# A change to a kernel

A Trainium2 kernel in raw Bass. Each change is traced through the code before it is run; then its result is given, and at the end why.

## The inputs

From the reference program:

~~~python
kernel_name = 'mk_conv_preact_d2_conv_nchw256_r2_e0f8a0'
~~~

The reference program's inputs, by name, type and shape:

~~~text
x: float32 [4, 128, 32, 32]
L0_conv_w_off: float32 [27, 128, 3, 3]
L0_conv_b_off: float32 [27]
L0_conv_weight: float32 [128, 128, 3, 3]
L0_conv_bias: float32 [128]
L0_conv_gamma: float32 [128]
L0_conv_beta: float32 [128]
L1_conv_w1: float32 [128, 128, 3, 3]
L1_conv_gamma1: float32 [128]
L1_conv_beta1: float32 [128]
L1_conv_w2: float32 [128, 128, 3, 3]
L1_conv_gamma2: float32 [128]
L1_conv_beta2: float32 [128]
~~~

## The kernel

This version passes the check below. Parts that the changes do not touch are left out, as marked.

~~~python
from contextlib import ExitStack
import concourse.bass as bass
from concourse import mybir
F32 = mybir.dt.float32
F32R = mybir.dt.float32r
I32 = mybir.dt.int32
ALU = mybir.AluOpType
ACT = mybir.ActivationFunctionType
AX = mybir.AxisListType
B, C, H, W = 4, 128, 32, 32
P = 128
K = 3
TAPS = K * K
HW = H * W
OFFC = 3 * TAPS
GRP = 32
EPS = 1e-5
BIG = 512
# ... lines 19 to 32 left out
WROWS = 8
WGRPS = H // WROWS
SPECULATED = 3
RING = 2
ROWS = H + 2
PW = W + 2
# ... lines 39 to 41 left out
def build(nc, x, w_off, b_off, wd, bias, gamma, beta, w1, g1, be1, w2, g2, be2, out):
# ... lines 43 to 47 left out
    with ExitStack() as ctx:
        def sb(name, shape, dt=F32, of=None):
            return (of or ctx).enter_context(nc.sbuf_tensor(name, shape, dt))
        def sem(name):
            return ctx.enter_context(nc.semaphore(name))
        GN0, GN8, GN1, BN1, BN2 = range(5)
        xs = sb("xs", [P, B, HW])
        xb = sb("xb", [P, B, HW])
        xhi = sb("xhi", [P, RING * ROWS, PW], F32R)
        xlo = sb("xlo", [P, RING * ROWS, PW], F32R)
# ... lines 58 to 60 left out
        q1 = sb("q1", [P, TAPS, P], F32R)
        with ExitStack() as own:
            wscr = sb("wscr", [P, C * TAPS], F32, own)
        q2 = sb("q2", [P, TAPS, P], F32R)
# ... lines 65 to 70 left out
        zpad = sb("zpad", [K * W, 2 * P])
        ident = sb("ident", [P, P])
        g32 = sb("g32", [P, P])
        g16 = sb("g16", [P, P])
# ... lines 75 to 80 stand in the diff
        coli = sb("coli", [P, K * WC], I32)
        rowi = sb("rowi", [P, WR], I32)
        ctab = sb("ctab", [P, K, WC])
        rtab = sb("rtab", [P, WR])
# ... lines 85 to 89 left out
        st = sb("st", [P, 5, 2 * B, 6])
        mv = sb("mv", [P, 5, B, 2])
        nsm = sb("nsm", [P, 5, 10, B])
# ... lines 93 to 120 left out
        r1 = sb("r1", [P, B, HW])
        PS = ctx.enter_context(nc.psum_tensor("PS", [P, 2 * B, BIG], F32))
# ... lines 123 to 127 left out
        Q_PS = PS[:, 2, P:P + K * P]
        FZ_PS = [PS[:, m, 0:P] for m in range(2)]
        FO_PS = [PS[:, 2 + m, 0:P] for m in range(2)]
        x_in = [sem(f"x_in{b}") for b in range(B)]
        woff_in, wd_in, w1_in, w2_in, vec_in, boff_in = (
            sem(n) for n in ("woff_in", "wd_in", "w1_in", "w2_in", "vec_in", "boff_in"))
        gps, consts, dch, pads, zeroed, tabs, tab_ok = (
            sem(n) for n in ("gps", "consts", "dch", "pads", "zeroed", "tabs", "tab_ok"))
        gn_in, gn_mean, gn_dev, gn_msq, gn_var, gn_std, gn_ok = (
            sem(n) for n in ("gn_in", "gn_mean", "gn_dev", "gn_msq", "gn_var", "gn_std", "gn_ok"))
        xhi_ok, xlo_ok, xn_ok = sem("xhi_ok"), sem("xlo_ok"), sem("xn_ok")
        xt_mm, xthi_ok, xtlo_ok, zpad_out = sem("xt_mm"), sem("xthi_ok"), sem("xtlo_ok"), sem("zpad_out")
        xt_out = [sem(f"xt_out{b}") for b in range(B)]
        patch_in = [sem(f"patch_in{i}") for i in range(PATCHES)]
        woff_t, woff_hi, woff_ok = sem("woff_t"), sem("woff_hi"), sem("woff_ok")
        wd_t, wd_hi, wd_ok = sem("wd_t"), sem("wd_hi"), sem("wd_ok")
        off_mm, off_tail, off_sum, off_t = (sem(n) for n in ("off_mm", "off_tail", "off_sum", "off_t"))
        rep_in = [sem(f"rep_in{b}") for b in range(B)]
        mask_ok, far_in, far_t, far_ok = (sem(n) for n in ("mask_ok", "far_in", "far_t", "far_ok"))
        hat_d, hat_a, hat_ok, rowm_ok, vt_ok = (sem(n) for n in ("hat_d", "hat_a", "hat_ok", "rowm_ok", "vt_ok"))
        s_mm, shi_ok, slo_ok = sem("s_mm"), sem("shi_ok"), sem("slo_ok")
        v_mm, vhi_ok, vlo_ok = sem("v_mm"), sem("vhi_ok"), sem("vlo_ok")
        o_mm, y_ok, y_done = sem("o_mm"), sem("y_ok"), sem("y_done")
        tern_fold, tern_ex, tern_in, tern_tr, tern_rd, tern_bc, tern_th, tern_c, tern_b, tern_ok = (
            sem(n) for n in ("tern_fold", "tern_ex", "tern_in", "tern_tr", "tern_rd", "tern_bc", "tern_th",
                             "tern_c", "tern_b", "tern_ok"))
        q_t, q_ok = sem("q_t"), sem("q_ok")
        f_om, f_pos, f_xn, f_xl, f_xw, f_zmm, f_z, f_v, f_s, f_mm, f_y, f_any = (
# ... lines 156 to 167 stand in the diff
        IN_LOOP = [(n, b) for b in range(B - 1) for n in (GN8, GN1) if (n, b) != (GN1, B - 2)]
        def images(n, b):
            return slice(b, B if n == GN0 and b else b + 1)
        def group_sums(n, b):
            at = images(n, b)
            if n == GN0:
                return PS[:, 6, at], PS[:, 6, B + at.start:B + at.stop]
            bank, col = (2, P) if (n, b) in IN_LOOP else (7, 0)
            col += 4 * (2 * b + (n == GN1))
            return PS[:, bank, col:col + 1], PS[:, bank, col + 2:col + 3]
        def scale_of(n, b):
            return nsm[:, n, 8, b:b + 1]
        def shift_of(n, b):
            return nsm[:, n, 9, b:b + 1]
        def inner(img, b):
            r = b % RING * ROWS + 1
            return img[:, r:r + H, 1:1 + W]
        def plain(b):
            return xb[:, b, :]
        def chunk(m, n):
            return m[:, n // 2, (n % 2) * BIG:(n % 2 + 1) * BIG]
        def ychunk(n):
            return plain(n // 2)[:, (n % 2) * BIG:(n % 2 + 1) * BIG]
        def chunk_rows(img, n):
            r = n // 2 % RING * ROWS + 1 + (n % 2) * (H // 2)
            return img[:, r:r + H // 2, 1:1 + W]
        def square(a):
            return a.rearrange("p (h w) -> p h w", w=W)
# ... lines 196 to 227 left out
        PARTS = ((0, 4), (4, TAPS))
# ... lines 229 to 242 left out
        def _(sp):
            for b in range(B):
                sp.dma_start(xs[:, b, :], x_v[:, b, :]).then_inc(x_in[b], 16)
# ... lines 246 to 280 left out
                store_pixels(b)
                replicate(b)
            for n in range(PATCHES, CHUNKS):
# ... lines 284 to 290 stand in the diff
        @block.gpsimd
        def _(pool):
            g = nc.gpsimd
# ... lines 294 to 308 left out
            for img in (xhi, xlo):
                m = img[:, :, :].bitcast(F32)
                by_image = m.rearrange("p (b r) w -> p b r w", b=RING)
# ... lines 312 to 322 left out
            for i, arrived in enumerate((w1_in, w2_in)):
                pool.wait_ge(arrived, 16)
                n = C * TAPS
                for level in range(FOLDS):
                    src = wraw[i] if level == 0 else fold[i]
                    n //= 2
                    g.tensor_tensor(fold[i][:, 0:n], src[:, 0:n], src[:, n:2 * n], ALU.add).then_inc(tern_fold, 1)
                    pool.wait_ge(tern_fold, FOLDS * i + level + 1)
            def distances(n):
# ... lines 332 to 337 left out
                g.tensor_tensor(hat_rows(n).rearrange("p (y x r) -> p y x r", y=K, x=K),
                                om_at(n, 0).unsqueeze(3).to_broadcast([P, K, K, WR]),
                                rtab[:, :].unsqueeze(1).unsqueeze(1).to_broadcast([P, K, K, WR]), ALU.subtract).then_inc(hat_d, 1)
                g.tensor_tensor(hat_cols(n).rearrange("p (y x j) -> p y x j", y=K, x=K),
                                om_at(n, TAPS).unsqueeze(3).to_broadcast([P, K, K, WC]),
                                ctab[:, :, :].unsqueeze(1).to_broadcast([P, K, K, WC]), ALU.subtract).then_inc(hat_d, 1)
            def outer(n):
# ... lines 345 to 350 left out
                g.tensor_tensor(rowm[:, n % 2, :, :].rearrange("p (y x) r -> p y x r", y=K),
                                hat_rows(n).rearrange("p (y x r) -> p y x r", y=K, x=K),
                                om_at(n, 2 * TAPS).unsqueeze(3).to_broadcast([P, K, K, WR]), ALU.mult).then_inc(rowm_ok, 1)
# ... lines 354 to 356 left out
                g.tensor_tensor(vt[:, n % 2, :, :].rearrange("p t (r j) -> p t r j", r=WR),
                                rowm[:, n % 2, :, :].unsqueeze(3).to_broadcast([P, TAPS, WR, WC]),
                                hat_cols(n).rearrange("p (t j) -> p t j", t=TAPS).unsqueeze(2)
                                .to_broadcast([P, TAPS, WR, WC]), ALU.mult).then_inc(vt_ok, 1)
            def add_y(b, h):
                pool.wait_ge(y_norm, b + 1)
                g.tensor_tensor(chunk(xs, 2 * b + h), chunk(xs, 2 * b + h), ychunk(2 * b + h), ALU.add).then_inc(x1_ok, 1)
            for n in range(-5, CHUNKS):
                if 0 <= n + 3 < CHUNKS:
                    outer(n + 3)
                if n + 5 < CHUNKS:
# ... lines 368 to 381 stand in the diff
            pe.wait_ge(consts, 3)
            pe.wait_ge(woff_in, 16)
            v = woff_raw[:, :].rearrange("o (c k) -> o k c", k=TAPS)
            for k in range(TAPS):
                last = t.transpose(PS[:, 0, k * OFFC:(k + 1) * OFFC], v[:, k, :], ident[0:OFFC, 0:OFFC])
            last.then_inc(woff_t, 1)
            def turn_deformable(m):
# ... lines 389 to 391 left out
                for k in range(K * m, K * m + K):
                    last = t.transpose(PS[:, 1 + m, (k % K) * P:(k % K + 1) * P], v[:, k, :], ident[:, :])
                last.then_inc(wd_t, 1)
            def group_mean(n, b):
                pe.wait_ge(gn_in, order(n, b) + 1)
                t.matmul(group_sums(n, b)[0], (g16 if n == GN8 else g32)[:, :], mv[:, n, images(n, b), 0],
                         start=True, stop=True).then_inc(gn_mean, 1)
            def group_square(n, b):
                pe.wait_ge(gn_dev, order(n, b) + 1)
                t.matmul(group_sums(n, b)[1], (g16 if n == GN8 else g32)[:, :], nsm[:, n, 1, images(n, b)],
                         start=True, stop=True).then_inc(gn_msq, 1)
            group_mean(GN0, 0)
            group_square(GN0, 0)
# ... lines 405 to 444 left out
            def sample(n, u):
# ... lines 446 to 454 left out
                hi, lo = (m[:, n % 2, :].rearrange("k (t q w) -> k q t w", t=TAPS, q=4) for m in (shi, slo))
# ... lines 456 to 462 left out
            def combine(b, k, piece):
# ... lines 464 to 469 left out
                for tap in PIECES[piece]:
                    ky, kx = K - 1 - tap // K, tap % K
                    s = (WROWS * k + ky) % 16
                    hi, lo = (m[:, s:s + WROWS, tap, :] for m in (vhi, vlo))
# ... lines 474 to 478 left out
            def far_turn():
                pe.wait_ge(far_in, 1)
                t.transpose(PS[0:1, 2, P:P + GRP], far[:, B:B + 1], ident[0:GRP, 0:GRP]).then_inc(far_t, 1)
# ... lines 482 to 496 left out
            def beside(n):
# ... lines 498 to 509 left out
                for b in range(B - 1):
                    for m, first in ((GN8, CH * (b + 1) + 3), (GN1, CH * (b + 2) + 1)):
# ... lines 512 to 514 left out
                        if (m, b) in IN_LOOP and n == first + 1:
                            group_square(m, b)
                            return gn_var, order(m, b) + 1
# ... lines 518 to 537 left out
            def conv_part(q, b, h, part, done):
                src, ready = ((xhi, xhi_ok), (xlo, xlo_ok))[part] if done is c1_mm else ((xhi, r1hi_ok), (xlo, r1lo_ok))[part]
                pe.wait_ge(ready, B + b + 1 if done is c1_mm else 2 * b + h + 1 + (h == 0))
                for k in range(TAPS):
                    r = b % RING * ROWS + h * (H // 2) + k // K
                    last = t.matmul(PS[:, 2 * b + h, :], q[:, k, :], src[:, r:r + H // 2, k % K:k % K + W],
# ... lines 544 to 549 stand in the diff
            near = pe.value_load(fari[0:1, 0:1], min_val=0, max_val=1)
            with pe.If(near == 1):
                for n in range(SPECULATED, CHUNKS):
                    slot(n)
                conv_part(q1, 0, 0, 0, c1_mm)
                for piece in range(1, len(PIECES)):
# ... lines 556 to 561 stand in the diff
                pe.wait_ge(vt_ok, SPECULATED + 4)
                n = SPECULATED - 1 + PATCHES
                pe.wait_ge(patch_in[n % PATCHES], patches_through(n))
                pe.sem_inc(v_mm, B * PAIRS - pairs_through(SPECULATED - 1))
# ... lines 566 to 586 left out
                for n, b in IN_LOOP:
                    group_mean(n, b)
                    group_square(n, b)
                pe.wait_ge(gn_var, order(*IN_LOOP[-1]) + 1)
                for step in range(2):
                    tern_sums(step)
                for i in range(2 * K):
                    turn_ternary(i)
# ... lines 595 to 615 stand in the diff
            act.dma_start(woff_raw[:, :], w_off.rearrange(flat)).then_inc(woff_in, 16)
            act.dma_start(wd_raw[:, :], wd.rearrange(flat)).then_inc(wd_in, 16)
# ... lines 618 to 630 stand in the diff
                    act.wait_ge(off_mm if n == GN0 else c1_mm, 2 * (b - RING) + 2)
                a.activation(inner(xhi, b), square(xs[:, b, :]), ACT.Identity, bias=shift_of(n, b),
                             scale=scale_of(n, b)).then_inc(xhi_ok, 1)
            def whole(n, b):
                a.activation(plain(b), xs[:, b, :], ACT.Identity, bias=shift_of(n, b),
                             scale=scale_of(n, b)).then_inc(xn_ok, 1)
            def normalise_y(b):
                act.wait_ge(gn_ok, order(GN8, b) + 1)
                a.activation(plain(b), plain(b), ACT.Identity, bias=shift_of(GN8, b),
                             scale=scale_of(GN8, b)).then_inc(y_norm, 1)
# ... lines 641 to 654 left out
            def hats(n):
# ... lines 656 to 659 left out
                a.activation(v, v, ACT.Relu, scale=-1.0, bias=1.0).then_inc(hat_ok, 1)
            def weights_hi(n, part):
# ... lines 662 to 664 left out
                lo, hi = (P * tap for tap in PARTS[part])
                a.activation(shi[:, n % 2, lo:hi], S_PS[:, lo:hi], ACT.Copy).then_inc(shi_ok, 1)
# ... lines 667 to 673 left out
            def output(b, k):
# ... lines 675 to 677 left out
                a.activation(plain(b)[:, k * WROWS * W:(k + 1) * WROWS * W], O_PS, ACT.Identity, bias=v_bias).then_inc(y_ok, 1)
            def centre_weights(i):
                act.wait_ge(tern_th, 1)
                a.activation(wraw[i][:, :], wraw[i][:, :], ACT.Identity, bias=tw[:, 36 + i:37 + i]).then_inc(tern_c, 1)
            def copy_weights(i):
                act.wait_ge(q_t, i + 1)
                a.activation((q1, q2)[i // K][:, i % K * K:i % K * K + K, :],
                             Q_PS.rearrange("p (k o) -> p k o", k=K), ACT.Copy).then_inc(q_ok, 1)
            def beside(n):
                for b in range(B - 1):
                    if n == CH * (b + 1) + 5:
                        root(GN8, b)
                    if n == CH * (b + 1) + 6:
                        normalise_y(b)
                    if b < B - 2 and n == CH * (b + 2) + 3:
                        root(GN1, b)
                    if b < B - 2 and n == CH * (b + 2) + 4:
                        heads(GN1, b)
                    if b < B - 2 and n == CH * (b + 2) + 5:
                        whole(GN1, b)
                if n in (TERN + 7, TERN + 8):
                    centre_weights(n - TERN - 7)
            def slot(n):
# ... lines 701 to 707 left out
                    copy_weights(TURNS.index(n))
                if n >= 0:
                    sampled_hi(n, 1)
                if n + 2 < CHUNKS:
# ... lines 712 to 717 stand in the diff
            for m in range(K):
                act.wait_ge(wd_t, m + 1)
                a.activation(wdhi[:, K * m:K * m + K, :], PS[:, 1 + m, 0:K * P].rearrange("p (k o) -> p k o", k=K),
                             ACT.Copy).then_inc(wd_hi, 1)
            root(GN0, 1)
            heads(GN0, 1)
            whole(GN0, 1)
            for b in range(2, B):
                for h in range(2):
                    tail(2 * b - 4 + h)
                heads(GN0, b)
                whole(GN0, b)
# ... lines 730 to 742 left out
            a.activation(warm[:, :], warm[:, :], ACT.Sqrt)
# ... lines 744 to 747 left out
            with act.If(near == 1):
                for n in range(SPECULATED, CHUNKS):
                    slot(n)
# ... lines 751 to 756 stand in the diff
                act.wait_ge(o_mm, PIECES_SPECULATED + 1)
                act.sem_inc(hat_ok, CHUNKS - SPECULATED - 4)
                act.wait_ge(shi_ok, 2 * SPECULATED + 4)
# ... lines 760 to 765 left out
                for b in range(B):
                    act.wait_ge(f_xw, b * TAPS * NT * 2) if b else None
                    a.activation(inner(xhi, 0), square(xs[:, b, :]), ACT.Identity, bias=shift_of(GN0, b),
                                 scale=scale_of(GN0, b)).then_inc(f_xn, 1)
                    a.activation(xnt[:, :], xs[:, b, :], ACT.Identity, bias=shift_of(GN0, b),
                                 scale=scale_of(GN0, b)).then_inc(f_xn, 1)
# ... lines 772 to 778 left out
                act.sem_inc(y_done, 1)
                for n, b in IN_LOOP:
                    root(n, b)
                    if n == GN8:
                        normalise_y(b)
                    else:
                        heads(n, b)
                        whole(n, b)
                for i in range(2):
# ... lines 788 to 816 stand in the diff
            steps = [0]
            def link(ins):
                steps[0] += 1
                ins.then_inc(dch, 1)
                dve.wait_ge(dch, steps[0])
# ... lines 822 to 827 stand in the diff
                if a_.shape[-1] == 1:
                    return d.scalar_tensor_tensor(out=out, in0=a_, scalar=a_, in1=c_, op0=ALU.mult, op1=ALU.add)
                link(d.tensor_tensor(scratch, a_, a_, ALU.mult))
                return d.tensor_tensor(out, scratch, c_, ALU.add)
            def deviation(n, b):
                s = small(n, b)
                dve.wait_ge(gn_mean, order(n, b) + 1)
                d.tensor_scalar(s[4], group_sums(n, b)[0], -1.0, None, ALU.mult)
                link(d.tensor_tensor(s[0], mv[:, n, images(n, b), 0], group_sums(n, b)[0], ALU.subtract))
                square_plus(s[1], s[0], mv[:, n, images(n, b), 1], s[3]).then_inc(gn_dev, 1)
# ... lines 838 to 860 stand in the diff
                src = xs[:, b, :] if n != GN8 else plain(b)
                return d.bn_stats(st[:, n, 2 * b + h, :], src[:, h * BIG:(h + 1) * BIG])
            def image_stats(n, b, last=True, halves=(0, 1)):
                for h in halves:
                    ins = half_stats(n, b, h)
                link(ins)
                ins = d.bn_aggr(mv[:, n, b, :], st[:, n, 2 * b:2 * b + 2, :])
                if last:
                    ins.then_inc(gn_in, 1)
            def stats_x1(b):
                dve.wait_ge(x1_ok, 2 * b + 2)
                image_stats(GN1, b)
            def tails(n, b):
                dve.wait_ge(xn_ok, (B if n == GN1 else 0) + b + 1)
                d.tensor_tensor(inner(xlo, b), square(plain(b)), inner(xhi, b), ALU.subtract).then_inc(xlo_ok, 1)
# ... lines 876 to 881 left out
            def weights_sums():
                dve.wait_ge(tern_fold, 2 * FOLDS)
                for i in range(2):
                    d.tensor_reduce(tw[:, 3 * i:3 * i + 1], fold[i][:, 0:C * TAPS >> FOLDS], AX.X, ALU.add)
                dve.wait_ge(tern_ex, 4)
                v = tw[:, 0:6].rearrange("p (i c) -> p i c", c=3)[:, :, 2]
                d.tensor_scalar(v, v, -1.0, None, ALU.mult).then_inc(tern_in, 1)
            def weights_reduce():
# ... lines 890 to 893 left out
                d.tensor_scalar(tw[0:6, 14:20], ident[0:6, 0:6], tw[0:6, 7:8], None, ALU.mult).then_inc(tern_rd, 1)
            def weights_thresholds():
# ... lines 896 to 906 left out
                d.tensor_tensor(upper, top, third, ALU.subtract).then_inc(tern_th, 1)
# ... lines 908 to 913 left out
            def ternary(i):
                dve.wait_ge(tern_b, i + 1)
                d.scalar_tensor_tensor(out=wraw[i][:, :], in0=wraw[i][:, :], scalar=tw[:, 32 + i:33 + i], in1=wscr[:, :],
                                       op0=ALU.is_gt, op1=ALU.subtract).then_inc(tern_ok, 1)
# ... lines 918 to 928 left out
            def largest(b):
                dve.wait_ge(off_t, 2 * b + 2)
                ins = d.tensor_reduce(far[:, b:b + 1], omr[0:GRP, b, 2:2 + H, 0:2 * TAPS], AX.XY, ALU.max,
# ... lines 932 to 939 left out
            def weights_lo(n, part):
                dve.wait_ge(shi_ok, 2 * n + part + 1)
                lo, hi = (P * tap for tap in PARTS[part])
                d.tensor_tensor(slo[:, n % 2, lo:hi], S_PS[:, lo:hi], shi[:, n % 2, lo:hi], ALU.subtract).then_inc(slo_ok, 1)
            def sampled_lo(n, u):
# ... lines 945 to 947 left out
                for src, places in v_parts(n, u):
                    last = d.tensor_tensor(places(vlo), src, places(vhi), ALU.subtract)
                last.then_inc(vlo_ok, 1)
            def beside(n):
# ... lines 952 to 955 left out
                for b in range(B - 1):
# ... lines 957 to 959 left out
                    if n == CH * (b + 1) + 5:
                        scale_shift(GN8, b, v_gamma, v_beta)
                    if b < B - 2:
                        if n == CH * (b + 2):
                            stats_x1(b)
                        if n == CH * (b + 2) + 3:
                            scale_shift(GN1, b)
                        if n == CH * (b + 2) + 6:
                            tails(GN1, b)
                if TERN <= n < TERN + 11 and n not in (TERN + 5, TERN + 6):
                    tern_step(n - TERN)
            def sums_read(n):
# ... lines 972 to 975 left out
                for b in range(B - 1):
                    for m, first in ((GN8, CH * (b + 1) + 3), (GN1, CH * (b + 2) + 1)):
                        if (m, b) in IN_LOOP and n == first:
                            deviation(m, b)
                        if (m, b) in IN_LOOP and n == first + 1:
                            variance(m, b)
            def slot(n):
                if n >= 0:
                    sampled_lo(n, 0)
                    sums_read(n)
                    sampled_lo(n, 1)
                if n + 2 < CHUNKS:
# ... lines 988 to 993 stand in the diff
            variance(GN0, 0)
            scale_shift(GN0, 0)
            dve.wait_ge(woff_hi, 1)
            d.tensor_tensor(woffT[:, :, GRP:GRP + OFFC], PS[:, 0, 0:TAPS * OFFC].rearrange("p (k o) -> p k o", k=TAPS),
                            woffT[:, :, 0:OFFC], ALU.subtract).then_inc(woff_ok, 1)
            dve.wait_ge(x_in[1], 16)
            image_stats(GN0, 1, last=False)
            tails(GN0, 0)
            for b in (2, 3):
                dve.wait_ge(x_in[b], 16)
                image_stats(GN0, b, last=b == B - 1)
# ... lines 1005 to 1007 left out
            link(d.tensor_scalar(ci[:, 3:4], ci[:, 0:1], 5, 1, ALU.logical_shift_right, ALU.bitwise_and))
            deviation(GN0, 1)
            d.tensor_copy(ctab[:, :, :].rearrange("p k j -> p (k j)"), coli[:, :])
            d.tensor_copy(rtab[:, :], rowi[:, :])
            link(d.tensor_copy(cf[:, 1:4], ci[:, 1:4]))
            variance(GN0, 1)
            link(d.scalar_tensor_tensor(out=cf[:, 0:1], in0=cf[:, 2:3], scalar=float(COL0[1]), in1=cf[:, 1:2],
                                        op0=ALU.mult, op1=ALU.subtract))
            scale_shift(GN0, 1)
            d.tensor_scalar(ctab[:, :, :], ctab[:, :, :], cf[:, 0:1], None, ALU.add).then_inc(tab_ok, 1)
            d.tensor_scalar(rtab[:, :], rtab[:, :], cf[:, 3:4], None, ALU.subtract).then_inc(tab_ok, 1)
            for m in range(K):
                dve.wait_ge(wd_hi, m + 1)
                d.tensor_tensor(wdlo[:, K * m:K * m + K, :], PS[:, 1 + m, 0:K * P].rearrange("p (k o) -> p k o", k=K),
                                wdhi[:, K * m:K * m + K, :], ALU.subtract).then_inc(wd_ok, 1)
            tails(GN0, 1)
            def pixels_lo(b):
                dve.wait_ge(xthi_ok, b + 1)
                d.tensor_tensor(xtt[:, b % 2, :, 1, :], T_PS[b % 2], xtt[:, b % 2, :, 0, :], ALU.subtract).then_inc(xtlo_ok, 1)
            def offsets(n):
# ... lines 1028 to 1030 left out
                d.scalar_tensor_tensor(out=omh[:, n % 2, :], in0=OFF_PS[n % 4][0:GRP, :], scalar=boffc[:, 0:1],
                                       in1=omt[:, n % 2, :], op0=ALU.add, op1=ALU.add).then_inc(off_sum, 1)
# ... lines 1033 to 1038 left out
            for n in range(2 * B):
                offsets(n)
                if n in (1, 3):
                    tails(GN0, 2 + n // 2)
# ... lines 1043 to 1050 left out
                slot(n)
            dve.wait_ge(far_ok, 1)
            before = steps[0]
            near = dve.value_load(fari[0:1, 0:1], min_val=0, max_val=1)
# ... lines 1055 to 1060 stand in the diff
                dve.wait_ge(f_om, 4)
                d.tensor_scalar(ci[:, 1:2], ci[:, 0:1], 5, None, ALU.logical_shift_right).then_inc(f_pos, 1)
                dve.wait_ge(f_pos, 1)
                d.tensor_copy(cf[:, 2:3], ci[:, 1:2])
# ... lines 1065 to 1068 left out
                d.tensor_scalar(bxf[:, :], bxf[:, :], cf[:, 1:2], None, ALU.add)
                d.tensor_scalar(rowj[:, :], colf[:, 0:NT], float(TR), cf[:, 2:3], ALU.mult, ALU.add).then_inc(f_pos, 1)
                dve.wait_ge(f_pos, 3)
                for b in range(B):
# ... lines 1073 to 1076 left out
                    d.tensor_tensor(y_, o[:, :, 0:TAPS, :], base, ALU.add)
                    d.tensor_tensor(x_, o[:, :, TAPS:2 * TAPS, :],
                                    bxf[:, :].unsqueeze(1).unsqueeze(3).to_broadcast([P, NT, TAPS, TR]), ALU.add)
# ... lines 1080 to 1082 left out
                for b in range(B):
                    d.memset(plain(b), 0.0).then_inc(f_pos, 1)
                dve.wait_ge(f_pos, 3 + 2 * B)
                for b in range(B):
                    d.tensor_scalar(plain(b), plain(b), v_bias, None, ALU.add).then_inc(f_pos, 1)
# ... lines 1088 to 1091 left out
                for b in range(B):
                    dve.wait_ge(f_xn, 2 * b + 2)
                    d.tensor_tensor(inner(xlo, 0), square(xnt[:, :]), inner(xhi, 0), ALU.subtract).then_inc(f_xl, 1)
                    dve.wait_ge(f_xl, b + 1)
                    with dve.Fori(0, TAPS) as k:
                        it = b * TAPS + k
                        done = [0]
                        def step(ins):
                            done[0] += 1
                            ins.then_inc(f_any, 1)
                            dve.wait_ge(f_any, it * 7 + 1 + done[0])
                        for j in range(NT):
# ... lines 1104 to 1107 left out
                            for part, src in enumerate((xhi, xlo)):
                                d.tensor_copy(xwin[:, part, j % 2, :, :],
                                              src[:, 1 + j * TR:1 + (j + 1) * TR, 1:1 + W]).then_inc(f_xw, 1)
# ... lines 1111 to 1120 left out
                        step(d.tensor_tensor(v, v, mask[at].unsqueeze(3).to_broadcast([P, NT, TR, NT]), ALU.mult))
                        for pt in range(NT):
                            for half in range(2):
# ... lines 1124 to 1126 left out
                                d.tensor_tensor(vany[:, half, :, :].rearrange("p j (a w) -> p j a w", w=W),
                                                r_.unsqueeze(3).to_broadcast([P, 4, TR, W]),
                                                c_.unsqueeze(1).to_broadcast([P, 4, TR, W]), ALU.mult).then_inc(f_v, 1)
# ... lines 1130 to 1134 left out
                            y = plain(b)[:, pt * P:(pt + 1) * P]
                            d.tensor_tensor(y, y, FO_PS[pt % 2], ALU.add).then_inc(f_y, 1)
                dve.wait_ge(y_done, 1)
                half_stats(GN8, B - 1, 0)
                for b in range(B - 1):
                    image_stats(GN8, b)
                    deviation(GN8, b)
                    variance(GN8, b)
                    scale_shift(GN8, b, v_gamma, v_beta)
                    if b < B - 2:
                        stats_x1(b)
                        deviation(GN1, b)
                        variance(GN1, b)
                        scale_shift(GN1, b)
# ... lines 1149 to 1205 stand in the diff
    import numpy as np
    import concourse.bacc as bacc
    from concourse.bass_utils import run_bass_kernel_spmd
    nc = bacc.Bacc("TRN2", target_bir_lowering=False, num_devices=1)
# ... lines 1210 to 1217 left out
~~~

## The check

Each version is built for the chip and then run in the instruction-level simulator with its race detector on. The run must end, and the outputs must be finite and agree with the reference within bounds. A version can fail by a data race, a semaphore race, a deadlock, NaN or inf, wrong values, a read of memory that it has not written, or a refusal by the build. The simulator fills memory that was never written with NaN and refuses most reads of bytes that still belong to an earlier tile. The race detector takes semaphore waits and drains, with what follows from them, as order. Queue order serves between TensorE's matmuls and transposes, except in the row-tile case below; on another engine it does not order a compute instruction's write after an earlier compute instruction's read, whatever the distance. It also counts as data races, when nothing orders them, two engines on one PSUM bank and 32-partition quadrant, reads included; two matmuls from different row tiles of one tiling mode into one bank and quadrant; and two Pool instructions in which different Q7 cores both read or both write the same 16 partitions, the cores being counted from each operand's start partition. A wait on an engine's compute instruction covers its earlier compute instructions. Most reads of SBUF or PSUM bytes last written under another tensor's name are refused, padding included.

## Change 1, to the kernel above

~~~diff
--- before.py
+++ after.py
@@ -75,6 +75,7 @@
         ones = sb("ones", [P, P])
         boffc = sb("boffc", [GRP, 1])
         warm = sb("warm", [GRP, 1])
+        eps = sb("eps", [P, 1])
         vec = sb("vec", [P, 8])
         ci = sb("ci", [P, 4], I32)
         cf = sb("cf", [P, 4])
@@ -156,12 +157,10 @@
             sem(n) for n in ("f_om", "f_pos", "f_xn", "f_xl", "f_xw", "f_zmm", "f_z", "f_v", "f_s", "f_mm", "f_y", "f_any"))
         y_norm, x1_ok = sem("y_norm"), sem("x1_ok")
         c1_mm, c2_mm = sem("c1_mm"), sem("c2_mm")
-        r1_ok, r1hi_ok, r1lo_ok = sem("r1_ok"), sem("r1hi_ok"), sem("r1lo_ok")
-        rx_ok, f_scaled, f_act, f_sum, f_relu, out_done = (
-            sem(n) for n in ("rx_ok", "f_scaled", "f_act", "f_sum", "f_relu", "out_done"))
+        r1_first, r1_ok, r1hi_ok, r1lo_ok = (sem(n) for n in ("r1_first", "r1_ok", "r1hi_ok", "r1lo_ok"))
+        f_scaled, f_relu, out_done = (sem(n) for n in ("f_scaled", "f_relu", "out_done"))
         out_ok = [sem(f"out_ok{n}") for n in range(2 * B)]
-        DVE_CHUNKS, POOL_CHUNKS = range(0, 2 * B, 2), range(1, 2 * B, 2)
-        OUT_ORDER = (0, 2, 1, 4, 3, 6, 5, 7)
+        POOL_CHUNKS = 3
         v_bias, v_gamma, v_beta, v_g1, v_be1, v_g2, v_be2 = (vec[:, i:i + 1] for i in range(7))
         def order(n, b):
             return {GN0: min(b, 1), GN8: 2 + 2 * b, GN1: 3 + 2 * b, BN1: 2 + 2 * B, BN2: 3 + 2 * B}[n]
@@ -284,7 +283,7 @@
                 fetch_patches(n)
             for n in range(CHUNKS - PATCHES, CHUNKS):
                 sp.wait_ge(patch_in[n % PATCHES], patches_through(n))
-            for n in OUT_ORDER:
+            for n in range(2 * B):
                 sp.wait_ge(out_ok[n], 1)
                 sp.dma_start(out_v[:, n // 2, (n % 2) * BIG:(n % 2 + 1) * BIG], ychunk(n)).then_inc(out_done, 16)
             sp.wait_ge(out_done, 16 * 2 * B)
@@ -368,14 +367,9 @@
                     distances(n + 5)
                 if n >= CH and n % CH in (7, 8):
                     add_y(n // CH - 1, n % CH - 7)
-            for n in DVE_CHUNKS:
-                pool.wait_ge(r1_ok, n + 1)
-                g.tensor_tensor(ychunk(n), chunk(r1, n), chunk(xs, n), ALU.add).then_inc(rx_ok, 1)
-            for m, n in enumerate(POOL_CHUNKS):
-                pool.wait_ge(f_act, m + 1)
-                g.tensor_tensor(ychunk(n), ychunk(n), chunk(r1, n), ALU.add).then_inc(f_sum, 1)
-            pool.wait_ge(f_relu, B)
-            g.tensor_tensor(ychunk(n), ychunk(n), chunk(xs, n), ALU.add).then_inc(out_ok[n], 1)
+            for n in range(POOL_CHUNKS):
+                pool.wait_ge(f_relu, n + 1)
+                g.tensor_tensor(ychunk(n), ychunk(n), chunk(xs, n), ALU.add).then_inc(out_ok[n], 1)
         @block.tensor
         def _(pe):
             t = nc.tensor
@@ -544,6 +538,22 @@
                                     start=(k == 0 and part == 0), stop=(k == TAPS - 1 and part == 1))
                 if part:
                     last.then_inc(done, 1)
+            def convolutions():
+                between = {(0, 0): [(group_mean, GN1, B - 2)],
+                           (0, 1): [(group_square, GN1, B - 2), (group_mean, GN8, B - 1)],
+                           (0, 2): [(group_square, GN8, B - 1)],
+                           (1, 2): [(group_mean, GN1, B - 1)], (1, 3): [(group_square, GN1, B - 1)]}
+                for b in range(B):
+                    for m in range(4):
+                        if (b, m) not in ((0, 0), (0, 1)):
+                            conv_part(q1, b, m // 2, m % 2, c1_mm)
+                        if b == 0 and m == 0:
+                            continue
+                        for sums, n, i in between.get((b, m - 1 if b == 0 else m), ()):
+                            sums(n, i)
+                for b in range(B):
+                    for m in range(4):
+                        conv_part(q2, b, m // 2, m % 2, c2_mm)
             for n in range(-2, SPECULATED):
                 slot(n)
             pe.wait_ge(far_ok, 1)
@@ -556,6 +566,7 @@
                     combine(B - 1, WGRPS - 1, piece)
                 conv_part(q1, 0, 0, 1, c1_mm)
                 pe.wait_ge(y_ok, WGRPS * B)
+                convolutions()
             with pe.Else():
                 t.matmul(O_PS, wdhi[:, 0, :], vhi[:, 0:WROWS, TAPS - 1, :], start=False, stop=True).then_inc(o_mm, 1)
                 pe.wait_ge(shi_ok, 2 * SPECULATED + 4)
@@ -595,21 +606,7 @@
                 pe.wait_ge(q_ok, 2 * K)
                 for part in range(2):
                     conv_part(q1, 0, 0, part, c1_mm)
-            between = {(0, 0): [(group_mean, GN1, B - 2)],
-                       (0, 1): [(group_square, GN1, B - 2), (group_mean, GN8, B - 1)],
-                       (0, 2): [(group_square, GN8, B - 1)],
-                       (1, 2): [(group_mean, GN1, B - 1)], (1, 3): [(group_square, GN1, B - 1)]}
-            for b in range(B):
-                for m in range(4):
-                    if (b, m) not in ((0, 0), (0, 1)):
-                        conv_part(q1, b, m // 2, m % 2, c1_mm)
-                    if b == 0 and m == 0:
-                        continue
-                    for sums, n, i in between.get((b, m - 1 if b == 0 else m), ()):
-                        sums(n, i)
-            for b in range(B):
-                for m in range(4):
-                    conv_part(q2, b, m // 2, m % 2, c2_mm)
+                convolutions()
         @block.scalar
         def _(act):
             a = nc.scalar
@@ -618,13 +615,22 @@
             act.wait_ge(zeroed, 2)
             act.dma_start(boffc[0:OFFC, :], b_off.rearrange("(c a) -> c a", a=1)).then_inc(boff_in, 16)
             a.activation(warm[:, :], warm[:, :], ACT.Sqrt)
-            act.wait_ge(zeroed, 3)
+            act.wait_ge(zeroed, 4)
             act.wait_ge(woff_t, 1)
             a.activation(woffT[:, :, 0:OFFC], PS[:, 0, 0:TAPS * OFFC].rearrange("p (k o) -> p k o", k=TAPS),
                          ACT.Copy).then_inc(woff_hi, 1)
             def root(n, b):
-                act.wait_ge(gn_var, order(n, b) + 1)
-                a.activation(nsm[:, n, 3, images(n, b)], nsm[:, n, 2, images(n, b)], ACT.Sqrt).then_inc(gn_std, 1)
+                if n in (GN8, GN1):
+                    act.wait_ge(gn_var, order(n, b) + 1)
+                    a.activation(nsm[:, n, 3, images(n, b)], nsm[:, n, 2, images(n, b)], ACT.Sqrt).then_inc(gn_std, 1)
+                    return
+                if n in (BN1, BN2):
+                    act.wait_ge(gn_in, order(n, b) + 1)
+                    var = mv[:, n, 0:1, 1]
+                else:
+                    act.wait_ge(gn_msq, order(n, b) + 1)
+                    var = group_sums(n, b)[1]
+                a.activation(nsm[:, n, 3, images(n, b)], var, ACT.Sqrt, bias=eps[:, 0:1]).then_inc(gn_std, 1)
             def heads(n, b):
                 act.wait_ge(gn_ok, order(n, b) + 1)
                 if b >= RING:
@@ -712,6 +718,29 @@
                     weights_hi(n + 2, 0)
                     weights_hi(n + 2, 1)
                 beside(n)
+            def finish():
+                root(GN1, B - 2)
+                root(GN8, B - 1)
+                normalise_y(B - 1)
+                heads(GN1, B - 2)
+                whole(GN1, B - 2)
+                root(GN1, B - 1)
+                heads(GN1, B - 1)
+                whole(GN1, B - 1)
+                root(BN1, 0)
+                act.wait_ge(gn_ok, order(BN1, 0) + 1)
+                for n, hi in [(1, 1), (0, 1), (1, 0)] + [(n, hi) for n in range(2, 2 * B) for hi in (1, 0)]:
+                    if (n, hi) == (0, 1):
+                        act.wait_ge(r1_first, 1)
+                    if hi and n // 2 >= RING:
+                        act.wait_ge(c2_mm, 2 * (n // 2 - RING) + 2)
+                    dst, src, done = ((chunk(r1, n), PS[:, n, :], r1_ok), (chunk_rows(xhi, n), square(PS[:, n, :]), r1hi_ok))[hi]
+                    a.activation(dst, src, ACT.Relu, bias=shift_of(BN1, 0), scale=scale_of(BN1, 0)).then_inc(done, 1)
+                root(BN2, 0)
+                act.wait_ge(gn_ok, order(BN2, 0) + 1)
+                for n in range(2 * B):
+                    act.wait_ge(f_scaled, n + 1)
+                    a.activation(ychunk(n), ychunk(n), ACT.Relu, bias=shift_of(BN2, 0)).then_inc(f_relu, 1)
             root(GN0, 0)
             heads(GN0, 0)
             whole(GN0, 0)
@@ -751,6 +780,7 @@
                 output(B - 1, WGRPS - 1)
                 act.wait_ge(y_ok, WGRPS * B)
                 act.sem_inc(y_done, 1)
+                finish()
             with act.Else():
                 act.wait_ge(vt_ok, SPECULATED + 4)
                 act.wait_ge(hat_d, 2 * SPECULATED + 10)
@@ -788,29 +818,7 @@
                     centre_weights(i)
                 for i in range(2 * K):
                     copy_weights(i)
-            root(GN1, B - 2)
-            root(GN8, B - 1)
-            normalise_y(B - 1)
-            heads(GN1, B - 2)
-            whole(GN1, B - 2)
-            root(GN1, B - 1)
-            heads(GN1, B - 1)
-            whole(GN1, B - 1)
-            root(BN1, 0)
-            act.wait_ge(gn_ok, order(BN1, 0) + 1)
-            for n in range(2 * B):
-                if n // 2 >= RING:
-                    act.wait_ge(c2_mm, 2 * (n // 2 - RING) + 2)
-                for dst, src, done in ((chunk_rows(xhi, n), square(PS[:, n, :]), r1hi_ok), (chunk(r1, n), PS[:, n, :], r1_ok)):
-                    a.activation(dst, src, ACT.Relu, bias=shift_of(BN1, 0), scale=scale_of(BN1, 0)).then_inc(done, 1)
-            root(BN2, 0)
-            act.wait_ge(gn_ok, order(BN2, 0) + 1)
-            for n in POOL_CHUNKS:
-                a.activation(ychunk(n), PS[:, n, :], ACT.Identity, bias=shift_of(BN2, 0),
-                             scale=scale_of(BN2, 0)).then_inc(f_act, 1)
-            for m, n in enumerate(POOL_CHUNKS):
-                act.wait_ge(f_sum, m + 1)
-                a.activation(ychunk(n), ychunk(n), ACT.Relu).then_inc(f_relu, 1)
+                finish()
         @block.vector
         def _(dve):
             d = nc.vector
@@ -822,6 +830,7 @@
             d.memset(warm[:, :], 0.0).then_inc(zeroed, 1)
             d.memset(boffc[:, :], 0.0).then_inc(zeroed, 1)
             d.memset(woffT[:, :, :].bitcast(F32), 0.0).then_inc(zeroed, 1)
+            d.memset(eps[:, :], EPS).then_inc(zeroed, 1)
             def small(n, b):
                 return [nsm[:, n, i, images(n, b)] for i in range(10)]
             def square_plus(out, a_, c_, scratch):
@@ -838,23 +847,33 @@
             def variance(n, b):
                 s = small(n, b)
                 if n in (BN1, BN2):
-                    var = mv[:, n, 0:1, 1]
+                    dve.wait_ge(gn_in, order(n, b) + 1)
                     d.tensor_scalar(s[4], mv[:, n, 0:1, 0], -1.0, None, ALU.mult)
-                else:
+                    d.tensor_scalar(s[7], mv[:, n, 0:1, 1], EPS, -0.5, ALU.add, ALU.mult).then_inc(gn_var, 1)
+                elif n != GN0:
                     dve.wait_ge(gn_msq, order(n, b) + 1)
-                    var = group_sums(n, b)[1]
-                d.tensor_scalar(s[2], var, EPS, None, ALU.add).then_inc(gn_var, 1)
+                    d.tensor_scalar(s[2], group_sums(n, b)[1], EPS, None, ALU.add)
+                    d.tensor_scalar(s[7], group_sums(n, b)[1], EPS, -0.5, ALU.add, ALU.mult).then_inc(gn_var, 1)
             def scale_shift(n, b, weight=None, shift=None):
                 s = small(n, b)
                 dve.wait_ge(gn_std, order(n, b) + 1)
+                if n == GN0:
+                    d.tensor_scalar(s[7], group_sums(n, b)[1], EPS, -0.5, ALU.add, ALU.mult).then_inc(gn_var, 1)
                 link(d.reciprocal(s[5], s[3]))
-                link(d.scalar_tensor_tensor(out=s[6], in0=s[5], scalar=-0.5, in1=s[5], op0=ALU.mult, op1=ALU.mult))
-                link(d.tensor_tensor(s[6], s[6], s[2], ALU.mult))
-                link(d.scalar_tensor_tensor(out=s[8], in0=s[6], scalar=1.5, in1=s[5], op0=ALU.add, op1=ALU.mult))
+                inverse = s[5]
+                if n == GN0 and b:
+                    link(d.tensor_tensor(s[6], s[5], s[5], ALU.mult))
+                    link(d.tensor_tensor(s[1], s[6], s[7], ALU.mult))
+                elif weight is None:
+                    link(d.scalar_tensor_tensor(out=s[1], in0=s[5], scalar=s[5], in1=s[7], op0=ALU.mult, op1=ALU.mult))
+                else:
+                    inverse = s[6]
+                    d.scalar_tensor_tensor(out=s[1], in0=s[5], scalar=s[5], in1=s[7], op0=ALU.mult, op1=ALU.mult)
+                    link(d.tensor_scalar(s[6], s[5], weight, None, ALU.mult))
+                link(d.scalar_tensor_tensor(out=s[8], in0=s[1], scalar=1.5, in1=inverse, op0=ALU.add, op1=ALU.mult))
                 if weight is None:
                     d.tensor_tensor(s[9], s[4], s[8], ALU.mult).then_inc(gn_ok, 1)
                 else:
-                    link(d.tensor_scalar(s[8], s[8], weight, None, ALU.mult))
                     d.scalar_tensor_tensor(out=s[9], in0=s[4], scalar=s[8], in1=shift, op0=ALU.mult,
                                            op1=ALU.add).then_inc(gn_ok, 1)
             def half_stats(n, b, h):
@@ -988,6 +1007,51 @@
                     weights_lo(n + 2, 0)
                     weights_lo(n + 2, 1)
                 beside(n)
+            def finish():
+                stats_x1(B - 2)
+                deviation(GN1, B - 2)
+                variance(GN1, B - 2)
+                dve.wait_ge(y_done, 1)
+                image_stats(GN8, B - 1, halves=(1,))
+                scale_shift(GN1, B - 2)
+                deviation(GN8, B - 1)
+                variance(GN8, B - 1)
+                scale_shift(GN8, B - 1, v_gamma, v_beta)
+                dve.wait_ge(y_norm, B)
+                d.tensor_tensor(xs[:, B - 1, :], xs[:, B - 1, :], plain(B - 1), ALU.add).then_inc(x1_ok, 2)
+                stats_x1(B - 1)
+                tails(GN1, B - 2)
+                deviation(GN1, B - 1)
+                variance(GN1, B - 1)
+                scale_shift(GN1, B - 1)
+                tails(GN1, B - 1)
+                def conv_stats(n, done):
+                    for m in range(2 * B):
+                        dve.wait_ge(done, m + 1)
+                        ins = d.bn_stats(st[:, n, m, :], PS[:, m, :])
+                    link(ins)
+                    d.bn_aggr(mv[:, n, 0, :], st[:, n, :, :]).then_inc(gn_in, 1)
+                conv_stats(BN1, c1_mm)
+                variance(BN1, 0)
+                scale_shift(BN1, 0, v_g1, v_be1)
+                dve.wait_ge(gn_ok, order(BN1, 0) + 1)
+                d.tensor_scalar(chunk(r1, 0), PS[:, 0, :], scale_of(BN1, 0), shift_of(BN1, 0), ALU.mult, ALU.add).then_inc(r1_first, 1)
+                dve.wait_ge(r1_first, 1)
+                d.tensor_scalar(chunk(r1, 0), chunk(r1, 0), 0.0, None, ALU.max).then_inc(r1_ok, 1)
+                for n in range(2 * B):
+                    dve.wait_ge(r1_ok, n + 1)
+                    dve.wait_ge(r1hi_ok, n + 1 + (n == 0))
+                    d.tensor_tensor(chunk_rows(xlo, n), square(chunk(r1, n)), chunk_rows(xhi, n), ALU.subtract).then_inc(r1lo_ok, 1)
+                conv_stats(BN2, c2_mm)
+                variance(BN2, 0)
+                scale_shift(BN2, 0, v_g2, v_be2)
+                dve.wait_ge(gn_ok, order(BN2, 0) + 1)
+                for n in range(2 * B):
+                    d.scalar_tensor_tensor(out=ychunk(n), in0=PS[:, n, :], scalar=scale_of(BN2, 0), in1=chunk(r1, n),
+                                           op0=ALU.mult, op1=ALU.add).then_inc(f_scaled, 1)
+                for n in range(POOL_CHUNKS, 2 * B):
+                    dve.wait_ge(f_relu, n + 1)
+                    d.tensor_tensor(ychunk(n), ychunk(n), chunk(xs, n), ALU.add).then_inc(out_ok[n], 1)
             dve.wait_ge(x_in[0], 16)
             image_stats(GN0, 0)
             deviation(GN0, 0)
@@ -1055,6 +1119,7 @@
             with dve.If(near == 1):
                 for n in range(SPECULATED, CHUNKS):
                     slot(n)
+                finish()
                 near_steps = steps[0]
             with dve.Else():
                 steps[0] = before
@@ -1149,57 +1214,8 @@
                         tails(GN1, b)
                 for step in range(11):
                     tern_step(step)
+                finish()
                 assert steps[0] == near_steps
-            stats_x1(B - 2)
-            deviation(GN1, B - 2)
-            variance(GN1, B - 2)
-            dve.wait_ge(y_done, 1)
-            image_stats(GN8, B - 1, halves=(1,))
-            scale_shift(GN1, B - 2)
-            deviation(GN8, B - 1)
-            variance(GN8, B - 1)
-            scale_shift(GN8, B - 1, v_gamma, v_beta)
-            dve.wait_ge(y_norm, B)
-            d.tensor_tensor(xs[:, B - 1, :], xs[:, B - 1, :], plain(B - 1), ALU.add).then_inc(x1_ok, 2)
-            stats_x1(B - 1)
-            tails(GN1, B - 2)
-            deviation(GN1, B - 1)
-            variance(GN1, B - 1)
-            scale_shift(GN1, B - 1)
-            tails(GN1, B - 1)
-            def conv_stats(n, done):
-                for m in range(2 * B):
-                    dve.wait_ge(done, m + 1)
-                    ins = d.bn_stats(st[:, n, m, :], PS[:, m, :])
-                link(ins)
-                link(d.bn_aggr(mv[:, n, 0, :], st[:, n, :, :]))
-            conv_stats(BN1, c1_mm)
-            variance(BN1, 0)
-            scale_shift(BN1, 0, v_g1, v_be1)
-            for n in range(2 * B):
-                dve.wait_ge(r1_ok, n + 1)
-                d.tensor_tensor(chunk_rows(xlo, n), square(chunk(r1, n)), chunk_rows(xhi, n), ALU.subtract).then_inc(r1lo_ok, 1)
-            conv_stats(BN2, c2_mm)
-            variance(BN2, 0)
-            scale_shift(BN2, 0, v_g2, v_be2)
-            dve.wait_ge(gn_ok, order(BN2, 0) + 1)
-            def scaled(m):
-                n = DVE_CHUNKS[m]
-                dve.wait_ge(rx_ok, m + 1)
-                d.scalar_tensor_tensor(out=ychunk(n), in0=PS[:, n, :], scalar=scale_of(BN2, 0),
-                                       in1=ychunk(n), op0=ALU.mult, op1=ALU.add).then_inc(f_scaled, 1)
-            scaled(0)
-            for m in range(B):
-                if m < B - 1:
-                    scaled(m + 1)
-                n = DVE_CHUNKS[m]
-                dve.wait_ge(f_scaled, m + 1)
-                d.scalar_tensor_tensor(out=ychunk(n), in0=ychunk(n), scalar=shift_of(BN2, 0),
-                                       in1=chunk(xs, n), op0=ALU.add, op1=ALU.max).then_inc(out_ok[n], 1)
-                if m:
-                    n = POOL_CHUNKS[m - 1]
-                    dve.wait_ge(f_relu, m)
-                    d.tensor_tensor(ychunk(n), ychunk(n), chunk(xs, n), ALU.add).then_inc(out_ok[n], 1)
 _INS = ["x", "L0_conv_w_off", "L0_conv_b_off", "L0_conv_weight", "L0_conv_bias", "L0_conv_gamma", "L0_conv_beta",
         "L1_conv_w1", "L1_conv_gamma1", "L1_conv_beta1", "L1_conv_w2", "L1_conv_gamma2", "L1_conv_beta2"]
 def kernel(**inputs):
~~~

### Trace

1. Hunks in order.
- New SBUF tensor `eps` [P,1].
- Semaphores: `r1_first` added; `rx_ok`, `f_act`, `f_sum` removed; `POOL_CHUNKS = 3`.
- SP stores chunks 0..7 in order.
- Pool tail: three adds of `xs` into `ychunk(n)` after `f_relu`.
- PE: `convolutions()` collects the old tail and is called in both branches.
- ACT: `zeroed` wait is 4; `root` reads variances directly with bias `eps` for GN0, BN1, BN2; `finish()` is called in both branches with a new BN1 order and a new final ReLU.
- DVE: memset of `eps`; `variance` and `scale_shift` reworked over `nsm` rows 1, 6, 7; `finish()` in both branches; chunk 0 of `r1` is made on DVE, incrementing `r1_first` and `r1_ok`; final combine rewritten.

2. `eps`: who writes it before ACT reads it? DVE writes it fourth among the `zeroed` increments shown: `warm`, `boffc`, `woffT`, `eps`. ACT does `act.wait_ge(zeroed, 4)` before any `root`. A [P,1] SBUF bias is legal for an activation, and a ScalarE read of PSUM is legal. Closed.

3. GN0 semaphore counts. `order(GN0, 0)=0`, `order(GN0, 1)=1`. ACT waits `gn_msq` 1 and 2, reads bank 6, and increments `gn_std`. DVE waits `gn_std`, reads the same bank 6 words for `s[7]`, and increments `gn_var` to 1 and 2. The two engines' reads of bank 6 are therefore ordered. `group_mean(GN0, 1)` needs `gn_in` 2, whose DVE increment follows `scale_shift(GN0, 0)`, so PE's next write is after both reads. The next PE use of bank 6 is in left-out lines; any wait there on `gn_var` 2 now covers both readers.

4. Are rows 1 and 7 of `nsm` safe? `s[1]` was PE's operand for `group_square`. DVE overwrites it after `gn_msq` (GN8, GN1) or after `gn_std`, which follows `gn_msq` (GN0). For BN1 and BN2 no PE reads it. `s[7]` is followed by `link(d.reciprocal(...))`, whose wait covers earlier DVE instructions. The unlinked `s[1]` in the weighted arm is followed by linked `s[6]`, and that wait covers it too. Closed.

5. Arithmetic. `s[7] = -0.5*(var+EPS)`, `s[1] = s5*s5*s7`, `s[8] = (s1+1.5)*s5`, a Newton step for the inverse root. With a weight, the last factor is `s5*weight`. GN0 with b=1 has three columns and avoids the scalar form by two `tensor_tensor` calls. GN0 with b=0 has one column, so `scalar=s[5]` is [P,1]. Closed.

6. BN counts. `gn_in` receives 2 from GN0, 8 from GN8 and GN1, then 11 and 12 from the two `bn_aggr` calls. ACT and DVE wait `order(BN1,0)+1 = 11`, then 12. ACT's read of `mv` and DVE's read overlap harmlessly. `gn_var` reaches 11 and 12 with no printed consumer. Closed.

7. Duplicated tails. Both DVE branches start from `before`, reach the same count as in the earlier assert, and `finish()` adds the same number of links. PE's `convolutions()` keeps its matmul order. Pool and SP tails stay outside the branches, reached in either case. Closed.

8. BN1 banks. ACT's list is (1,1), (0,1), (1,0), (2,1), (2,0), ..., (7,0). The first reads bank 1 while DVE reads bank 0: different banks. `if (n, hi) == (0, 1): act.wait_ge(r1_first, 1)` orders ACT's bank 0 read after DVE's. PE's first conv2 matmul waits `r1hi_ok` 2, so it follows (0,1) and the DVE read. The part 1 pass on bank 0 waits `r1lo_ok` 2; bank 1 is written after that, and DVE reached `r1lo_ok` 2 only after `r1_ok` 2, which needs ACT's (1,0). Middle trip, b=1, h=0: `r1hi_ok` 4 covers (2,0), which precedes (3,1) on ACT. Last trip, b=3, h=1: `r1lo_ok` 8 covers (7,0). Closed.

9. `xhi` and `xlo` reuse. Chunk 4's `hi` write waits `c2_mm` 2, chunk 6's waits 4. DVE's `xlo` write waits the matching `r1hi_ok` and inherits that. Chunk 0 waits `r1hi_ok` 2 since chunk 1 is issued first. Closed.

10. `r1_ok` now has two producers. On DVE: `d.tensor_scalar(chunk(r1, 0), chunk(r1, 0), 0.0, None, ALU.max).then_inc(r1_ok, 1)`. On ACT: (1,0) gives `then_inc(done, 1)` with `done = r1_ok`. The first reader is DVE's `dve.wait_ge(r1_ok, n + 1)` with n=0, threshold 1, followed by a read of `chunk(r1, 0)`. Which increment meets threshold 1? Both producers follow `r1_first`: DVE's max directly, ACT's (1,0) after (0,1). Nothing orders the DVE max against ACT's (1,0).

11. Does another wait repair this? `dve.wait_ge(r1hi_ok, n + 1 + (n == 0))` needs 2, which gives (1,1) and (0,1), not the max. No `link` stands between the max and the `tensor_tensor` that reads it. Queue order does not cover it: the Trainium skill's VectorE page says a same-engine read-after-write is not made safe by the drain. If ACT's (1,0) increments first, the wait passes with the max in flight. In likely timing ACT has two 512-element activations against one DVE op, so DVE's increment comes first and the values are right. The wait can still be met by either engine's increment, which the check counts as a semaphore race.

12. At n=1, threshold 2 requires both increments, so it is sound. From n=2 on, ACT alone supplies them in order. The ambiguity is confined to threshold 1. By contrast `x1_ok`, also fed by two engines, has DVE's +2 after `stats_x1(B - 2)` waited for 6, so those are ordered.

13. Final combine. DVE writes `PS*scale + r1`, ACT does `Relu(y + shift)`, Pool adds `xs` for n=0..2 and DVE for n=3..7. This equals the former `max(bn+r1+x, x)`. Threshold n+1 on `f_scaled` and `f_relu` has one producer each. DVE's overwrite of `xb` follows its own `tails` reads through `xlo_ok`, PE and `c1_mm`. `out_ok[n]` has one producer per n. Closed.

14. Weighing: bank ordering, arithmetic and counts hold on the printed lines. The one fault found is the threshold-1 wait on `r1_ok`, reachable by unordered increments from DVE and ACT in either branch. It exists in the dependency structure even when timing gives right values. The forecast is a semaphore race; the same lines could instead be reported as a data race on `chunk(r1, 0)`.

Verdict before the run: it fails with a semaphore race (chance of passing: 17 in 100).

### Result

The version failed with a semaphore race.

~~~text
SemaphoreRace: DVE (I-6068) waits for semaphore $200 r1_ok >= 1, which can be met by DVE (I-6066) (incremented it to 1) and also by Activation (I-4987) (incremented it to 2), Activation (I-4989) (incremented it to 3), Activation (I-4991) (incremented it to 4): on hardware the wait may pass after either.
~~~

## Trying a fix

Steps 10 and 11 found this fault: I-6068 is the threshold-1 wait on $200 r1_ok, I-6066 the DVE max, I-4987 ACT's (1, 0). The max needs a count only DVE raises; r1_first, already DVE's alone, can supply it, with r1_ok left to ACT.

~~~diff
--- before.py
+++ after.py
@@ -1038,7 +1038,7 @@
                 d.tensor_scalar(chunk(r1, 0), PS[:, 0, :], scale_of(BN1, 0), shift_of(BN1, 0), ALU.mult, ALU.add).then_inc(r1_first, 1)
                 dve.wait_ge(r1_first, 1)
-                d.tensor_scalar(chunk(r1, 0), chunk(r1, 0), 0.0, None, ALU.max).then_inc(r1_ok, 1)
+                d.tensor_scalar(chunk(r1, 0), chunk(r1, 0), 0.0, None, ALU.max).then_inc(r1_first, 1)
                 for n in range(2 * B):
-                    dve.wait_ge(r1_ok, n + 1)
+                    dve.wait_ge(r1_ok if n else r1_first, n or 2)
                     dve.wait_ge(r1hi_ok, n + 1 + (n == 0))
                     d.tensor_tensor(chunk_rows(xlo, n), square(chunk(r1, n)), chunk_rows(xhi, n), ALU.subtract).then_inc(r1lo_ok, 1)
~~~

The max raises r1_first to 2, which chunk 0 waits for; ACT's wait for 1 stays safe because the second increment follows the first through DVE's own wait. ACT alone raises r1_ok to 7, and chunks 1 to 7 wait for 1 to 7, so bank ordering through r1lo_ok remains. The risks are a left-out wait on r1_ok for 8 and a later fault that the first message hid. Both look small, and a pass is likely. Chance of passing: 88 in 100.

The patched version passed the check.

The pass confirms that separating the producers removes the race, and it shows no fault hidden behind it; the patched version was not run on a chip. The patch cures the fault: DVE's max counts only in `r1_first`, ACT's copies only in `r1_ok`. It adds no wait: for its `r1` data chunk 0 waits for the max and chunk n for ACT's nth `r1_ok` increment, and the waits on `r1hi_ok` are unchanged. The printed lines show no other place to mend.

## Why change 1 failed

The deciding rule is in the message: a wait that different increments can meet is refused unless order settles which one it counts. Before the change ACT alone raised `r1_ok`, in chunk order, so each threshold named one increment.

On a chip (not run), the Trainium skill's VectorE page says the drain does not make a same-engine read-after-write safe, so an early pass could read stale `r1`. ACT must first finish two activations of 512 columns per partition, against one DVE operation, so the bad order is unlikely. Harm is possible but not shown.

The trace in hindsight. The forecast before the run was right. Steps 10 and 11 decided it.

Step 12 is false in "threshold 2 requires both increments" and in "confined to threshold 1". ACT's (1, 0) and (2, 0) alone supply 2, since neither waits for the max. Threshold 3 can likewise be met by ACT alone, through chunk 3, or by two of its increments and the max, so "From n=2 on, ACT alone supplies them in order" fails at n=2 too. Threshold 4 cannot: ACT's (4, 0) follows the wait for `c2_mm` 2, which needs `r1lo_ok` 2 and so a finished max. The data of chunk n is still covered for n ≥ 1, because threshold n + 1 needs at least n ACT increments. The patched version mends these thresholds too, by the wait `n or 2` on the chosen semaphore.

Step 14 left open a data race on `chunk(r1, 0)`; the message reports the semaphore race. Step 3 left later bank 6 use to left-out lines. The pass of the patched version supports the arithmetic and bank steps.

To carry over. When one item of a loop moves to another engine but still increments the loop's shared semaphore, ask for each threshold which subsets of increments can reach it. An increment that the wait does not count, and that could help meet it in place of one that it counts, must be ordered after the wait or after the increments that it counts. Where it is not, add that order, or give the producers separate semaphores and recount the thresholds.
